# A change to a kernel

A Trainium2 kernel in Tile. Each change is traced through the code before it is run; then its result is given, and at the end why.

## The inputs

From the reference program:

~~~python
kernel_name = 'mk_conv_attn_hybrid_d2_conv_nchw384_2a8d00'
~~~

The reference program's inputs, by name, type and shape:

~~~text
x: float32 [8, 384, 32, 32]
L0_conv_qkv_w: float32 [384, 1152]
L0_conv_qkv_b: float32 [1152]
L0_conv_proj_w: float32 [384, 384]
L0_conv_proj_b: float32 [384]
L0_conv_mlp_w1: float32 [2, 192]
L0_conv_mlp_b1: float32 [192]
L0_conv_mlp_w2: float32 [192, 8]
L0_conv_mlp_b2: float32 [8]
L1_attn_qkv_w: float32 [1152, 384]
L1_attn_proj_w: float32 [384, 384]
L1_attn_proj_b: float32 [384]
L1_ffn_W1: float32 [1536, 384]
L1_ffn_b1: float32 [1536]
L1_ffn_W2: float32 [384, 1536]
L1_ffn_b2: float32 [384]
~~~

## The kernel

This version passes the check below. Parts that the changes do not touch are left out, as marked.

~~~python
from contextlib import ExitStack
import concourse.bass as bass
import concourse.tile as tile
from concourse import bass_isa, mybir
from concourse._compat import with_exitstack
from concourse.bass import ts
from concourse.masks import make_identity
F32 = mybir.dt.float32
F32R = mybir.dt.float32r
AF = mybir.ActivationFunctionType
ALU = mybir.AluOpType
AX = mybir.AxisListType
PSUM = bass.MemoryType.PSUM
DRAM = bass.MemoryType.DRAM
P = 128
QP = P // 2
B, C, IH, IW = 8, 384, 32, 32
N = IH * IW
KC = C // P
MT = N // P
HALF = 512
NH = N // HALF
H0, D0 = 8, 48
S0 = 64
NP0 = H0 // 2
NF0 = NP0 - 1
FR = D0 // NF0
HID = 192
HC = HID // 2
RW = 2 * IW - 1
NREL = RW * RW
QROWS = P // IW
GW = 2 * IH - QROWS
GROUPS = 32
H1, D1 = 6, 64
NP1 = H1 // 2
FF = 4 * C
FC = FF // P
# ... lines 39 to 42 left out
LAG = 2
class _Later:
    def __init__(self):
        self.due = []
    def after(self, steps, work):
        self.due.append([steps, work])
    def step(self):
# ... lines 50 to 66 left out
class _Shared:
    def __init__(self, tc, ctx):
# ... lines 69 to 73 left out
        self.ones = self.pool.tile([P, P], F32, tag="ones", name="ones")
        nc.gpsimd.memset(self.ones, 1.0)
    def mm2(self, name):
        return self.ps.tile([P, NH, HALF], F32, tag="p", name=name)
    def image(self, name):
        return self.pool.tile([P, KC, N], F32, tag="x", name=name)
    def weights(self, name):
        return self.pool.tile([P, KC * 3 * C], F32, tag="w", name=name)
class _Weights:
    def __init__(self, tc, ins, ready, shared):
        self.nc, self.ins, self.ready, self.shared = tc.nc, ins, ready, shared
    def load(self, here, mean):
        self.w = here.rearrange("p (k c) -> p k c", k=KC)
        self.mean = mean
        self.nc.scalar.dma_start(
            self.w, self.ins["L1_attn_qkv_wT"].rearrange("(k p) c -> p k c", p=P)
        )
# ... lines 91 to 95 left out
        for at in range(0, 3 * C, 2 * HALF):
# ... lines 97 to 106 left out
        for at, n, pm in self.sums:
# ... lines 108 to 121 left out
        self.nc, self.ready, self.x1, self.shared = tc.nc, ready, x1, shared
# ... lines 123 to 129 left out
def _layer0(tc, ins, x1, sums, shared, weights, beside):
# ... lines 131 to 133 left out
    kept = keep.enter_context(tc.tile_pool(name="a_kept", bufs=1, side="right"))
    with ExitStack() as ctx:
        const = ctx.enter_context(tc.tile_pool(name="a_const", bufs=1))
        qkp = ctx.enter_context(tc.tile_pool(name="a_qk", bufs=NP0))
        ep = ctx.enter_context(tc.tile_pool(name="a_e", bufs=9))
        small = ctx.enter_context(tc.tile_pool(name="a_small", bufs=2))
        dram = keep.enter_context(tc.tile_pool(name="a_dram", bufs=2, space=DRAM))
        mm2 = shared.mm2
        rsqrt = shared.rsqrt
        def etile(name, shape=(P, N)):
            return ep.tile(list(shape), F32, tag="e", name=name)
        def flat2(t):
            return t.rearrange("p h q -> p (h q)")
        later = _Later()
        over = kept.tile([P, 1], F32, tag="over", name="over")
        nc.gpsimd.memset(over, -1.0)
        SP = S0 - D0
        v = const.tile([P, MT, H0, S0], F32, tag="v", name="v")
        nc.gpsimd.memset(v, 1.0)
        def backwards(last, *dims):
            dims = [(1, n) if isinstance(n, int) else n for n in dims]
            return bass.AP(last.tensor, last.offset, [last.ap[0]] + [[-s, n] for s, n in dims])
# ... lines 156 to 162 left out
        b2 = const.tile([P, 1], F32, tag="b2", name="b2")
        nc.vector.memset(rel[:, QL:], 0.0)
        nc.vector.memset(w2, 0.0)
        nc.vector.memset(b2, 0.0)
        for r in range(2):
            src = ins["rel"]
            nc.scalar.dma_start(
                rel[r:P:QT, 0:QL], bass.AP(src.tensor, src.offset + r * NREL, [[QN, P // QT], [1, QL]])
            )
            src = ins["L0_conv_mlp_w1"]
            nc.scalar.dma_start(
                w1[r:P:QT], bass.AP(src.tensor, src.offset + r * HID, [[0, P // QT], [1, HID]])
            )
        def load_hidden_rest():
            with nc.allow_non_contiguous_dma(reason="a bias, once"):
                nc.scalar.dma_start(
                    w2[:, :, 0:H0], ins["L0_conv_mlp_w2"].rearrange("(k p) h -> p k h", p=HC)
                )
            for g in range(P // QT):
                nc.scalar.dma_start(b2[g * QT : g * QT + H0], ins["L0_conv_mlp_b2"].unsqueeze(1))
        table = dram.tile([H0, NREL], F32, tag="table", name="table", bufs=1)
        def load(b):
            t = shared.image(f"xn{b}")
            for k in range(KC):
                nc.sync.dma_start(t[:, k], x[b, ts(k, P)].rearrange("p h w -> p (h w)"))
            return t
        first = load(0)
        with nc.allow_non_contiguous_dma(reason="a bias, once"):
            nc.sync.dma_start(b1, ins["L0_conv_mlp_b1"].rearrange("(k p) -> p k", p=HC))
        grow = const.tile([P, H0, GW, IW], F32, tag="grow", name="grow")
        assert FR == S0 - D0
        both = shared.weights("w0")
        wqk = both[:, 0 : KC * 2 * C].rearrange(
            "p (k s h d) -> p k s h d", k=KC, s=2, d=S0
        )
        wv = both[:, KC * 2 * C :].rearrange("p (k c) -> p k c", k=KC)
        bqk = const.tile([P, 2, NF0], F32, tag="bqk", name="bqk")
        bv = const.tile([P, C], F32, tag="bv", name="bv")
        wp = kept.tile([P, NF0, C], F32, tag="wp", name="wp")
# ... lines 202 to 204 left out
        qkv_w, qkv_b = ins["L0_conv_qkv_w"], ins["L0_conv_qkv_b"]
        raw = grow.rearrange("p h w x -> p (h w x)")[:, 0 : KC * 2 * C].rearrange(
            "p (k s c) -> p k s c", k=KC, s=2
        )
        nc.sync.dma_start(
            raw.rearrange("p k s c -> p k (s c)"),
            qkv_w[:, 0 : 2 * C].rearrange("(k p) c -> p k c", p=P),
        )
        late = grow[:, H0 - 3 :].rearrange("p h w x -> p (h w x)")
        early = late[:, GW * IW : GW * IW + KC * 3 * C], late[:, 0 : 3 * C]
        def place_weights_qk():
            whole = 2 * NF0 * D0
            for s in range(2):
                nc.vector.tensor_copy(
                    wqk[:, :, s, :, 0:D0],
                    raw[:, :, s, 0:whole].rearrange("p k (h d) -> p k h d", d=D0),
                )
                for j in range(2):
                    at = whole + j * D0
                    nc.vector.tensor_copy(
                        wqk[:, :, s, j::2, D0:S0],
                        raw[:, :, s, at : at + D0].rearrange("p k (c d) -> p k c d", d=FR),
# ... lines 227 to 238 stand in the diff
                                    qkv_b.tensor, qkv_b.offset + s * C + at, [[1, n], [step, NF0]]
                                ),
                            )
        def load_weights_v_out():
            nc.scalar.dma_start(wv, qkv_w[:, 2 * C : 3 * C].rearrange("(k p) c -> p k c", p=P))
            nc.scalar.dma_start(bv, qkv_b[2 * C : 3 * C].partition_broadcast(P))
            pw = ins["L0_conv_proj_w"]
            for j in range(2):
                last = (2 * NF0 + j) * D0
                for row, n, at, step in (
                    (j * S0 + SP, D0, j * D0, 2 * D0),
                    (j * S0, FR, last, FR),
                ):
                    nc.scalar.dma_start(
                        wp[row : row + n],
                        bass.AP(
                            pw.tensor, pw.offset + at * C, [[C, n], [step * C, NF0], [1, C]]
                        ),
                    )
                nc.scalar.dma_start(wl[j * S0 + SP : (j + 1) * S0], pw[last : last + D0])
            with nc.allow_non_contiguous_dma(reason="a bias, once"):
# ... lines 260 to 270 stand in the diff
                            ph[0:HC, i], w1[g * QT : g * QT + 2, ts(k, HC)],
                            rel[g * QT : g * QT + 2, ts(r, HALF)], start=True, stop=True,
                        )
                    hid = etile(f"hid{r}{k}{a}", (HC, 2, HALF))
                    nc.scalar.activation(
                        hid.rearrange("p i q -> p (i q)"), ph[0:HC].rearrange("p i q -> p (i q)"),
                        AF.Gelu, bias=b1[:, k : k + 1],
                    )
                    hids[k, a] = hid
            return hids
        tiny = const.tile([P, 2], F32, tag="tiny", name="tiny")
# ... lines 282 to 287 stand in the diff
                        pb[ts(g, QT), 0], w2[:, k, :], hids[k, g // 2][:, g % 2],
# ... lines 289 to 295 stand in the diff
                nc.sync.dma_start(
                    table[:, NREL - at - n : NREL - at],
                    part[g * QT : g * QT + H0, HALF - n : HALF],
                )
        def grow_load(h, c, staged):
            run = (WR - 1) * RW + IW
            wide = oT[:, staged, 0 : WR * RW] if staged else etile(f"wide{h}_{c}", (P, WR * RW))
            for dy in range(QROWS):
                src = table[h : h + 1, :]
                at = src.offset + NREL - 1 - (WR * (c + 1) + QROWS - 2 - dy) * RW - 2 * (IW - 1)
                nc.sync.dma_start(
                    wide[ts(dy, IW), 0:run], bass.AP(src.tensor, at, [[1, IW], [1, run]])
                )
            return wide
        def grow_turn(h, c, wide):
            last = (WR - 1) * RW + IW - 1
            turned = backwards(wide[:, last : last + 1], (RW, WR), IW)
            if c % 2 == 0:
                nc.scalar.copy(grow[:, h, ts(c, WR), :], turned)
            else:
                nc.vector.tensor_copy(grow[:, h, ts(c, WR), :], turned)
        def group_norm(b, xn):
            stats = small.tile([P, KC, NH, 6], F32, tag="gst", name=f"gst{b}")
            there = dram.tile([C, NH * 6], F32, tag="there", name=f"there{b}")
            back = dram.tile([C, 2], F32, tag="back", name=f"back{b}")
            gs = small.tile([GROUPS, C // GROUPS * NH, 6], F32, tag="gs", name=f"gs{b}")
            mv = small.tile([GROUPS, 2], F32, tag="gmv", name=f"gmv{b}")
            of = small.tile([GROUPS, C // GROUPS, 2], F32, tag="gof", name=f"gof{b}")
            sc = small.tile([P, KC, 2], F32, tag="gsc", name=f"gsc{b}")
            def measure(k):
                for h in range(NH):
# ... lines 327 to 337 left out
            def scatter():
# ... lines 339 to 344 left out
                nc.gpsimd.tensor_copy(of, mv.unsqueeze(1).to_broadcast([GROUPS, C // GROUPS, 2]))
# ... lines 346 to 359 left out
        def project_qk(b, xn):
# ... lines 361 to 363 left out
            for pair in range(NF0):
                t = qk[pair]
                for s in range(2):
                    pq = mm2(f"pq{b}_{pair}_{s}")
                    for k in range(KC):
                        for h in range(NH):
# ... lines 370 to 377 left out
                    bias = bqk[:, s, pair : pair + 1]
                    if s == 0:
                        nc.vector.tensor_scalar(
                            t[:, s], flat2(pq), bias, D0**-0.5, ALU.add, ALU.mult
                        )
                    else:
                        nc.scalar.activation(t[:, s], flat2(pq), AF.Identity, bias=bias)
# ... lines 385 to 408 left out
        def scores(b, qk, u, weigh):
            pair, h, m2 = u
            s = [mm2(f"s{b}_{pair}_{h}_{m2}_{j}") for j in range(2)]
            for i in range(2):
                for c in range(2):
                    for j in range(2):
                        rows = slice(j * S0, j * S0 + D0)
# ... lines 416 to 434 left out
        def weigh(b, u, es):
            pair, h, m2 = u
            if m2 == 0:
                acc[b, pair] = mm2(f"o{b}_{pair}_{h}")
            po = acc[b, pair]
            for i in range(2):
                for r in range(2):
                    keys = ts(r, QP)
                    for j in range(2):
                        nc.tensor.matmul(
                            po[ts(j, S0), r], v[keys, 2 * m2 + i, 2 * pair + j, :],
                            es[j][keys, ts(i, HALF)], start=(m2 == 0 and i == 0),
                            stop=(m2 == MT // 2 - 1 and i == 1),
                        )
            if m2 < MT // 2 - 1:
                return None
            o = oT[:, pair, ts(h, HALF)]
            nc.scalar.copy(o, po[:, 0])
            def finish():
                nc.vector.tensor_add(o, po[:, 1], o)
                if h == NH - 1:
                    divide(b, pair)
            return finish
        def divide(b, pair):
            o = oT[:, pair]
            sd = dram.tile([2, N], F32, tag="sd", name=f"sd{b}_{pair}")
            rd = dram.tile([2, N], F32, tag="rd", name=f"rd{b}_{pair}")
            mine = sums[:, b, pair]
            inv = kept.tile([P, 2 * N // P], F32, tag="inv", name=f"inv{b}_{pair}", bufs=2)
            for j in range(2):
                nc.sync.dma_start(sd[j : j + 1], oT[j * S0 : j * S0 + 1, pair])
            with nc.allow_non_contiguous_dma(reason="sums"):
                nc.sync.dma_start(mine, sd.rearrange("j (p c) -> (j p) c", c=2 * N // P))
                nc.gpsimd.tensor_tensor(inv, mine, over.to_broadcast([P, 2 * N // P]), ALU.pow)
                nc.sync.dma_start(rd.rearrange("j (p c) -> (j p) c", c=2 * N // P), inv)
            rb = []
            def spread():
                rb.append(kept.tile([P, N], F32, tag="rb", name=f"rb{b}_{pair}"))
                for j in range(2):
                    nc.sync.dma_start(rb[0][ts(j, S0)], rd[j].partition_broadcast(S0))
                later.after(2, multiply)
            def multiply():
                nc.gpsimd.tensor_mul(o, o, rb[0])
                if b == B - 1:
                    if pair < NF0:
                        for j in range(2):
                            nc.gpsimd.memset(oT[j * S0 : j * S0 + SP, pair], 0.0)
                elif pair == NF0:
                    for c in range(NF0):
                        for j in range(2):
                            row = j * S0 + SP + c * FR
                            nc.sync.dma_start(
                                oT[j * S0 : j * S0 + SP, c], oT[row : row + FR, pair]
                            )
            later.after(2 if pair == NF0 else 3, spread)
        pps = {}
        def products(b, m, pairs):
            if (b, m) not in pps:
                pps[b, m] = mm2(f"pp{b}_{m}")
            for k in pairs:
                for h in range(NH):
                    nc.tensor.matmul(
                        pps[b, m][:, h], (wp[:, k] if k < NF0 else wl)[:, ts(m, P)],
                        oT[:, k, ts(h, HALF)],
                        start=(k == 0), stop=(k == (NF0 if b == B - 1 else NF0 - 1)),
                    )
        def residuals(b, temp):
            res = []
            for m in range(KC):
                res.append(temp(f"res{b}_{m}"))
                nc.sync.dma_start(res[m], x[b, ts(m, P)].rearrange("p h w -> p (h w)"))
            return res
        def project_out(b, res, pairs):
            for m in range(KC):
                products(b, m, pairs)
                nc.vector.scalar_tensor_tensor(
                    res[m], flat2(pps[b, m]), bp[:, m : m + 1], res[m], ALU.add, ALU.add
                )
                nc.sync.dma_start(x1[b][ts(m, P), :], res[m])
        units = [
            (pair, h, m2) for pair in range(NP0) for h in range(NH) for m2 in range(MT // 2)
        ]
        stages = group_norm(0, first)
        for stage in stages[:3]:
            stage()
        place_weights_qk()
        nc.scalar.activation(tiny[:, 1:2], tiny[:, 0:1], AF.Gelu)
# ... lines 522 to 534 stand in the diff
                for at, work in ((4, weights.subtract), (6, weights.heads)) for k in range(KC)
            ), (9, weights.store),
        ):
            later.after(at, work)
        parts = [(h, c) for h in range(H0) for c in range(4)]
        waiting = []
        def grow_loads(n, staged=None):
            for _ in range(n):
                part = parts.pop(0)
                waiting.append((*part, grow_load(*part, staged)))
        def grow_turns(n):
# ... lines 546 to 554 stand in the diff
        project_v(0, first)
        for b in range(B):
            held = []
            for i, u in enumerate(units):
                done = held.pop(0) if len(held) == LAG else None
                held.append(
                    (u, scores(b, qk, u, lambda: weigh(b, *done) if done else None))
                )
                if i == (8 if b == 0 else 1) and b + 1 < B:
                    xn = load(b + 1)
                    for at, stage in zip((5, 6, 7, 10, 13), group_norm(b + 1, xn)):
                        later.after(at, stage)
                if i == 3 and b > 0:
                    project_out(b - 1, residuals(b - 1, etile), range(NF0))
                if b == B - 1:
                    for at, work in beside:
                        if at == i:
                            work()
                later.step()
            if b + 1 < B:
                qk = project_qk(b + 1, xn)
            for done in held:
                finish = weigh(b, *done)
# ... lines 578 to 581 left out
        for m in range(KC):
            products(B - 1, m, range(NF0))
        later.finish()
    def load_rest(temp):
        rest.extend(residuals(B - 1, temp))
    def finish():
        project_out(B - 1, rest, range(NF0, NP0))
# ... lines 589 to 591 left out
def _range_check(tc, sums, flag, temp):
# ... lines 593 to 595 left out
    def over():
        good.append(temp("good"))
# ... lines 598 to 600 left out
    def worst():
        nc.vector.tensor_scalar(good[0], good[0], -1.0, 1.0, ALU.mult, ALU.add)
        bad.extend((temp("bad"), temp("worst")))
# ... lines 604 to 611 left out
def _layer0_shifted(tc, ins, x1):
    nc = tc.nc
    x = ins["x"]
    with ExitStack() as ctx:
        const = ctx.enter_context(tc.tile_pool(name="g_const", bufs=1))
# ... lines 617 to 622 left out
        wqk = const.tile([P, KC, 2, H0, S0], F32, tag="wqk", name="wqk")
# ... lines 624 to 632 left out
        for k in range(KC):
            for s in range(2):
                nc.sync.dma_start(
                    wqk[:, k, s, :, 0:D0],
                    qkv_w[ts(k, P), ts(s, C)].rearrange("p (h d) -> p h d", d=D0),
                )
        nc.sync.dma_start(wv, qkv_w[:, 2 * C : 3 * C].rearrange("(k p) c -> p k c", p=P))
        nc.sync.dma_start(bv, qkv_b[2 * C : 3 * C].partition_broadcast(P))
        for h in range(H0):
            rows = slice((h % 2) * S0, (h % 2) * S0 + D0)
            for s in range(2):
                at = s * C + h * D0
# ... lines 645 to 651 left out
        one = ctx.enter_context(tc.tile_pool(name="g_one", bufs=1))
        two = ctx.enter_context(tc.tile_pool(name="g_two", bufs=2))
        sp = ctx.enter_context(tc.tile_pool(name="g_s", bufs=4))
        small = ctx.enter_context(tc.tile_pool(name="g_small", bufs=4))
# ... lines 656 to 662 left out
        def load(b):
            t = xp.tile([P, KC, N], F32, tag="x", name="x")
            nc.sync.dma_start(t, x[bass.ds(b, 1)].rearrange("o (k p) h w -> p (o k) (h w)", p=P))
            return t
# ... lines 667 to 714 left out
        def project_qk(b, pair, xn):
            qk = two.tile([P, 2, N], F32, tag="qk", name=f"qk{pair}")
            for s in range(2):
                for h in range(NH):
# ... lines 719 to 726 left out
                    bias = bqk[:, s, pair : pair + 1]
# ... lines 728 to 734 left out
        def batch(b, xt):
# ... lines 736 to 738 left out
            oT = one.tile([P, NP0, N], F32, tag="oT", name=f"oT")
            qks, pts = {}, {}
            def scores(u):
# ... lines 742 to 747 left out
                rows = slice(j * S0, j * S0 + D0)
# ... lines 749 to 769 left out
            def weigh(u, e):
# ... lines 771 to 787 left out
                rows = slice(j * S0, (j + 1) * S0)
# ... lines 789 to 813 left out
def _relative_bias(tc, ins, grow):
    nc = tc.nc
    with ExitStack() as ctx:
        once = ctx.enter_context(tc.tile_pool(name="r_once", bufs=1))
        pool = ctx.enter_context(tc.tile_pool(name="r_pool", bufs=2))
        psum = ctx.enter_context(tc.tile_pool(name="r_psum", bufs=2, space=PSUM))
        dram = ctx.enter_context(tc.tile_pool(name="r_dram", bufs=1, space=DRAM))
# ... lines 821 to 824 left out
        b2 = once.tile([H0, 1], F32, tag="b2", name="b2")
# ... lines 826 to 832 left out
        for at in range(0, NREL, HALF):
            n = min(HALF, NREL - at)
            hid = pool.tile([HC, 2, HALF], F32, tag="hid", name=f"hid{at}")
            for k in range(2):
                ph = psum.tile([HC, HALF], F32, tag="ph", name=f"ph{at}_{k}")
# ... lines 838 to 841 left out
            pb = psum.tile([H0, HALF], F32, tag="pb", name=f"pb{at}")
# ... lines 843 to 862 left out
def _layer1(tc, ins, x1, out, shared, start, before=None, check=None):
    nc = tc.nc
    with ExitStack() as ctx:
        def pool(name, bufs):
            return ctx.enter_context(tc.tile_pool(name=name, bufs=bufs, reuse_waits="tile"))
# ... lines 868 to 871 left out
        small = pool("b_small", 2)
        dram = ctx.enter_context(tc.tile_pool(name="b_dram", bufs=2, space=DRAM))
        later = _Later()
        mm2 = shared.mm2
        rsqrt, ones = shared.rsqrt, shared.ones
        def wtile(name, shape=(P, N)):
            return work.tile(list(shape), F32, tag="w", name=name)
        def flat2(t):
            return t.rearrange("p h q -> p (h q)")
        def load(b):
            if b % 2 == 0:
                t = shared.image(f"bx{b}")
            else:
                t = xp.tile([P, KC, N], F32, tag="x", name=f"bx{b}")
            nc.sync.dma_start(t, x1[b].rearrange("(k p) n -> p k n", p=P))
            return t
# ... lines 888 to 903 left out
        b2 = per_partition("L1_ffn_b2")
# ... lines 905 to 943 left out
        def token_sums(name, xs, sqs):
            pst = mm2("ts" + name)
            for k in range(len(xs)):
                for i, s in enumerate((xs[k], sqs[k])):
                    for h in range(NH):
                        nc.tensor.matmul(
                            pst[ts(2 * i + h, 32), 0], ones[:, 0:32], s[:, ts(h, HALF)],
                            start=(k == 0), stop=(k == len(xs) - 1),
                        )
            rows = wtile("tr" + name, (P, HALF))
            nc.scalar.copy(rows, pst[:, 0])
            d = dram.tile([4, HALF], F32, tag="ts", name="td" + name)
            nc.sync.dma_start(d, rows[0:P:32])
            c = small.tile([P, 2, MT], F32, tag="tc", name="tc" + name)
            with nc.allow_non_contiguous_dma(reason="statistics"):
                nc.sync.dma_start(
                    c, bass.AP(d.tensor, d.offset, [[MT, P], [N, 2], [1, MT]])
                )
            return c
# ... lines 963 to 970 left out
        def project_qk(b, pair, s, xt, dst, sq, step=True, middle=None):
# ... lines 972 to 997 left out
        def head_sums(b, pair, sq, d):
            pst = mm2(f"hs{b}_{pair}")
# ... lines 1000 to 1005 left out
            rows = wtile(f"hr{b}_{pair}", (P, HALF))
# ... lines 1007 to 1039 left out
        def project_v(b, xt, m2, c=None, copy=nc.vector.tensor_copy):
# ... lines 1041 to 1058 left out
        def sign_weights(name, weights, chunks, size):
            raw = []
            mine = small.tile([P, NG], F32, tag="mine", name=f"mine{name}")
            mean = small.tile([P, NG], F32, tag="mean", name=f"mean{name}")
            def load():
                for g in range(NG):
                    raw.append(wtile(f"raw{name}{g}", (P, chunks, size)))
                    nc.sync.dma_start(
                        raw[g], ins[name].rearrange("(k p) c -> p k c", p=P)[:, :, ts(g, size)]
                    )
            def total(g):
                nc.vector.tensor_reduce(mine[:, g : g + 1], raw[g], AX.XY, ALU.add)
            def means():
                pm = mm2(f"gm{name}")
                nc.tensor.matmul(pm[:, 0, 0:NG], ones, mine, start=True, stop=True)
                nc.vector.tensor_scalar_mul(mean, pm[:, 0, 0:NG], -1.0 / (size * chunks * P))
            def sign(g):
                w = weights()
                nc.scalar.activation(
                    w[:, :, ts(g, size)], raw[g], AF.Sign, bias=mean[:, g : g + 1]
# ... lines 1079 to 1081 left out
            return load, total, means, sign
        acc, total, folded = {}, {}, {}
        def scores(b, qk, kc, u, weigh):
            pair, h, m2 = u
            s = [mm2(f"s{b}_{pair}_{h}_{m2}_{j}") for j in range(2)]
            for i in range(2):
                for c in range(2):
                    for j in range(2):
                        rows = ts(j, D1)
                        nc.tensor.matmul(
                            s[j][ts(c, QP), i],
                            qk[pair, 1][rows, ts(4 * m2 + 2 * i + c, QP)],
                            qk[pair, 0][rows, ts(h, HALF)], start=True, stop=True,
# ... lines 1095 to 1097 left out
            for j in range(2):
                e = wtile(f"e{b}_{pair}_{h}_{m2}_{j}")
# ... lines 1100 to 1104 left out
                es.append(e)
            if finish is not None:
                finish[0]()
            for j, e in enumerate(es):
                if m2 == 0:
                    total[j] = e
                elif m2 == 1:
                    t = wtile(f"t{b}_{pair}_{h}_{j}")
# ... lines 1113 to 1116 left out
                if m2 == MT // 2 - 1:
                    if h == 0:
                        folded[pair, j] = wtile(f"f{b}_{pair}_{j}")
                    t = total[j]
                    nc.vector.tensor_add(
                        folded[pair, j][:, ts(h, HALF)], t[:, 0:HALF], t[:, HALF:N]
# ... lines 1123 to 1126 left out
        def weigh(b, oT, u, es):
            pair, h, m2 = u
            if m2 == 0:
                acc[pair] = mm2(f"o{b}_{pair}_{h}")
            po = acc[pair]
            for i in range(2):
                for r in range(2):
                    keys = ts(r, QP)
                    for j in range(2):
                        at = pair * P + j * D1
                        nc.tensor.matmul(
                            po[ts(j, D1), r], v[keys, 2 * m2 + i, at : at + D1],
                            es[j][keys, ts(i, HALF)], start=(m2 == 0 and i == 0),
                            stop=(m2 == MT // 2 - 1 and i == 1),
                        )
            if m2 < MT // 2 - 1:
                return None
            o = oT[:, pair, ts(h, HALF)]
            return (
                lambda: nc.scalar.copy(o, po[:, 0]),
                lambda: nc.vector.tensor_add(o, po[:, 1], o),
            )
# ... lines 1149 to 1167 stand in the diff
                nc.sync.dma_start(sd, rows[0:P:32])
                nc.sync.dma_start(inv, spread(sd))
            def invert():
# ... lines 1171 to 1182 stand in the diff
            for h in range(NH):
                for j in range(2):
                    nc.tensor.matmul(
                        pst[ts(j, D1), h], ones[:, 0:D1], folded[pair, j][:, ts(h, HALF)],
                        start=True, stop=True,
                    )
            rb = room.tile([P, N], F32, tag="rb", name=f"rb{b}_{pair}")
            for h in range(NH):
                cols = ts(h, HALF)
                nc.vector.reciprocal(rb[:, cols], pst[:, h])
                nc.vector.tensor_mul(oT[:, pair, cols], oT[:, pair, cols], rb[:, cols])
        def project_out(b, oT, xt, then, between=None, parts=1):
            pps = []
            for pairs in (range(NP1 - 1), range(NP1 - 1, NP1)):
                if between is not None and NP1 - 1 in pairs:
                    between()
                for m in range(KC):
                    if len(pps) <= m:
                        pps.append(mm2(f"pp{b}_{m}"))
                    for h in range(NH):
                        for k in pairs:
                            nc.tensor.matmul(
                                pps[m][:, h], wp[:, k, ts(m, P)], oT[:, k, ts(h, HALF)],
                                start=(k == 0), stop=(k == NP1 - 1),
                            )
                    if NP1 - 1 in pairs:
                        for i in range(parts if m == KC - 1 else 1):
                            n = N // (parts if m == KC - 1 else 1)
                            cols = ts(i, n)
                            nc.vector.scalar_tensor_tensor(
                                xt[:, m, cols], flat2(pps[m])[:, cols], bp[:, m : m + 1],
# ... lines 1214 to 1216 left out
        def store(b, xt, k, cols=slice(0, N)):
# ... lines 1218 to 1220 left out
        def layer_norm(b, xt, c):
            high = wide.tile([P, KC, N], F32R, tag="o", name=f"un{b}")
            parts = []
            token_stats(f"f{b}", c)
            nc.gpsimd.tensor_mul(c[:, 0], c[:, 0], c[:, 1])
            r = dram.tile([2, N], F32, tag="lr", name=f"lr{b}")
            with nc.allow_non_contiguous_dma(reason="statistics"):
                nc.sync.dma_start(bass.AP(r.tensor, r.offset, [[MT, P], [N, 2], [1, MT]]), c)
            shift, scale = wtile(f"ls{b}"), wtile(f"lc{b}")
            nc.sync.dma_start(scale, r[1].partition_broadcast(P))
            nc.sync.dma_start(shift, r[0].partition_broadcast(P))
            un = [wtile(f"un{b}_{k}") for k in range(KC)]
            def scaled(k):
                nc.vector.tensor_mul(un[k], xt[:, k], scale)
            def shifted(k):
                nc.vector.tensor_sub(un[k], un[k], shift)
                nc.scalar.copy(high[:, k], un[k])
            def low(k):
                t = work.tile([P, N], F32R, tag="w", name=f"lun{b}_{k}")
                nc.vector.tensor_sub(t, un[k], high[:, k].bitcast(F32))
                parts.append((high[:, k], t))
# ... lines 1242 to 1250 left out
            return parts, begin, finish
        def largest(name, parts):
            mine = small.tile([P, 1], F32, tag="qm", name="qm" + name)
            nc.vector.tensor_reduce(mine, parts, AX.X, ALU.max)
            top = small.tile([P, 1], F32, tag="qt", name="qt" + name)
# ... lines 1256 to 1261 left out
        def evict(y, py, bias, parts, m, engine):
            if engine is nc.scalar:
                nc.scalar.activation(y, flat2(py), AF.Identity, bias=bias[:, m : m + 1])
            else:
                nc.vector.tensor_scalar_add(y, flat2(py), bias[:, m : m + 1])
            nc.vector.tensor_reduce(
                parts[:, m : m + 1], y, AX.X, ALU.max, apply_absolute_value=True
            )
        def feed_forward_1(b, un, between):
            y1, py = [], {}
            parts = small.tile([P, FC], F32, tag="parts1", name=f"parts1_{b}")
# ... lines 1273 to 1312 left out
        def feed_forward_2(b, supply, between, xt):
            py = [mm2(f"y2p{b}_{m}") for m in range(KC)]
            def products(k, m):
                for i in range(2):
                    for h in range(NH):
                        nc.tensor.matmul(
                            py[m][:, h], w2[:, k, ts(m, P)], supply.parts[k][i][:, ts(h, HALF)],
                            start=(k == 0 and i == 0), stop=(k == FC - 1 and i == 1),
                        )
            for k in range(FC):
# ... lines 1323 to 1328 left out
                later.step()
# ... lines 1330 to 1334 left out
            parts = small.tile([P, KC], F32, tag="parts2", name=f"parts2_{b}")
            for m in range(KC):
                evict(y2[:, m], py[m], b2, parts, m, nc.vector if m == 1 else nc.scalar)
            top = largest(f"2_{b}", parts)
# ... lines 1339 to 1346 left out
            for k in range(KC):
                later.after(k + 1, lambda k=k: add(k))
        def head_rows(b):
            return dram.tile([NP1, 8, HALF], F32, tag="hs", name=f"hd{b}")
        def attention_inputs(b, xt, rest=(), sums=None):
# ... lines 1352 to 1355 left out
            tk = token_sums(f"a{b}", *sums)
            def head(pair, *steps):
                head_sums(b, pair, sq, d)
                normalise_qk(b, pair, qk, d, kc, steps)
            for pair in range(NP1):
                for s in range(2):
                    project_qk(b, pair, s, xt, qk, sq)
                    if (pair, s) == (0, 1):
                        token_stats(f"a{b}", tk)
                    if s == 0 and pair > 0:
                        head(pair - 1, *((3, 3) if pair == 1 else (5, 4)))
            for work in rest:
                work()
                later.step()
            for m2 in range(MT // 2):
                project_v(b, xt, m2, tk)
            head(NP1 - 1, 4, 4)
            return qk, kc
        def kc_tile(b):
            return small.tile([P, NP1, 2, MT], F32, tag="kc", name=f"kc{b}")
        units = [
            (pair, h, m2) for pair in range(NP1) for h in range(NH) for m2 in range(MT // 2)
        ]
        xt = first
        for name, weights, shape, at, totals, means, signs in (
            ("L1_ffn_W1T", lambda: w1, (KC, FF // NG), 2, (5, 5, 5, 6, 6), 8, (9, 9, 9, 10, 10)),
            ("L1_ffn_W2T", lambda: w2, (FC, C // NG), 7, (10, 11, 12, 13, 14), 16, (17, 18, 19, 22, 23)),
        ):
            stages = sign_weights(name, weights, *shape)
            later.after(at, stages[0])
            later.after(means, stages[2])
            for g in range(NG):
                later.after(totals[g], lambda g=g, stages=stages: stages[1](g))
                later.after(signs[g], lambda g=g, stages=stages: stages[3](g))
        later.after(1, rest_of_pools)
        qk, kc = attention_inputs(0, xt)
        behind = None
        for b in range(B):
            assert B // NG == 1
            ffn, more = b < NG, b + 1 < B
            oT = None
            if b == 1 and check is not None:
                for i, stage in enumerate(check(wtile)):
                    later.after(2 * i + 5, stage)
            held = []
            for i, u in enumerate(units):
                done = held.pop(0) if len(held) == LAG else None
# ... lines 1403 to 1410 stand in the diff
                        behind()
                        behind = None
                    oT = wide.tile([P, KC, N], F32, tag="o", name=f"oT{b}")
                    ahead = load(b + 1) if more else None
                    if more:
                        *ahead_sums, stages = fold(f"a{b + 1}", ahead)
                        for at, stage in zip((13, 14, 15, 19, 20), stages):
                            later.after(at - i, stage)
            if not more:
                for done in held:
                    weigh_last(b, oT, done)
                later.finish()
                divide_last(b, oT, NP1 - 1)
                project_out(b, oT, xt, lambda m, cols: store(b, xt, m, cols), parts=NH)
                break
            if not ffn:
# ... lines 1427 to 1433 stand in the diff
                behind = lambda b=b, oT=oT, xt=xt: project_out(
                    b, oT, xt, lambda m, _: store(b, xt, m)
                )
            else:
                nqk, sq, d, nkc = {}, {}, head_rows(b + 1), kc_tile(b + 1)
                def project(pair, s, step=True, middle=None):
                    return project_qk(b + 1, pair, s, ahead, nqk, sq, step, middle)
                def normalise(pair, *steps):
                    normalise_qk(b + 1, pair, nqk, d, nkc, steps)
# ... lines 1443 to 1449 stand in the diff
                two = wtile(f"two{b}")
                nc.vector.tensor_add(two, xt[:, 0], xt[:, 1])
# ... lines 1452 to 1463 stand in the diff
                take()
                later.step()
                head_sums(b + 1, 0, sq, d)
                take = project(1, 1, step=False)
                normal()
                take()
                def between_1(m):
                    if m == 2:
                        normalise(0, 5, 2)
                    elif m == 4:
                        head_sums(b + 1, 1, sq, d)
                        normalise(1, 5, 3)
                y1, top = feed_forward_1(b, un, between_1)
                project(2, 0)
                quant_scale(top)
                supply = Supply(b, y1, top)
                supply.gelu(0)
                supply.gelu(1)
                supply.split(0)
                project(2, 1, step=False)()
                supply.split(1)
                supply.gelu(2)
                project_v(b + 1, ahead, MT // 2 - 1, copy=nc.scalar.copy)
                def between_2(k):
# ... lines 1488 to 1490 left out
                    elif k == 4:
                        token_stats(f"a{b + 1}", tk)
                    elif k > 4 and (k - 5) % 2 == 0:
                        scale_v(tk, (k - 5) // 2)
# ... lines 1495 to 1497 left out
def tile_conv_attn_hybrid(ctx: ExitStack, tc: tile.TileContext, ins, out):
    dram = ctx.enter_context(tc.tile_pool(name="x1", bufs=1, space=DRAM))
    x1 = dram.tile([B, C, N], F32, tag="x1", name="x1")
    ready = dram.tile([P, KC * 3 * C], F32, tag="ready", name="ready")
# ... lines 1502 to 1504 left out
    with ExitStack() as main, tc.manual_schedule():
        shared = _Shared(tc, main)
        start = _Start(tc, ready, x1, shared)
        before = _layer0(
            tc, ins, x1, sums, shared, _Weights(tc, ins, ready, shared),
            [(5, start.load_weights), (6, start.load_image)],
        )
        _layer1(
            tc, ins, x1, out, shared, start, before,
# ... lines 1514 to 1516 left out
    with tc.If(out_of_range > 0):
        _layer0_shifted(tc, ins, x1)
        with ExitStack() as again, tc.manual_schedule():
            shared = _Shared(tc, again)
            start = _Start(tc, ready, x1, shared)
            start.load_weights()
            start.load_image()
            _layer1(tc, ins, x1, out, shared, start)
# ... lines 1525 to 1557 left out
~~~

## The check

Each version is built for the chip and then run in the instruction-level simulator with its race detector on. The run must end, and the outputs must be finite and agree with the reference within bounds. A version can fail by a data race, a semaphore race, a deadlock, NaN or inf, wrong values, a read of memory that it has not written, or a refusal by the build. The simulator fills memory that was never written with NaN and refuses most reads of bytes that still belong to an earlier tile. Tile gives a tile its slot at its first write; tiles of one tag take their slots in the order in which the code first writes them, while other ready work may be reordered; a deadlock over slots is found when the kernel is built. The race detector takes semaphore waits and drains, with what follows from them, as order. Queue order serves between TensorE's matmuls and transposes, except in the row-tile case below; on another engine it does not order a compute instruction's write after an earlier compute instruction's read, whatever the distance. It also counts as data races, when nothing orders them, two engines on one PSUM bank and 32-partition quadrant, reads included; two matmuls from different row tiles of one tiling mode into one bank and quadrant; and two Pool instructions in which different Q7 cores both read or both write the same 16 partitions, the cores being counted from each operand's start partition. A wait on an engine's compute instruction covers its earlier compute instructions. Most reads of SBUF or PSUM bytes last written under another tensor's name are refused, padding included.

## Change 1, to the kernel above

~~~diff
--- before.py
+++ after.py
@@ -227,12 +227,12 @@
                     )
         def load_bias_qk():
             with nc.allow_non_contiguous_dma(reason="a bias, once"):
-                for j in range(2):
-                    for row, n, at, step in (
-                        (j * S0, D0, j * D0, 2 * D0),
-                        (j * S0 + D0, FR, (2 * NF0 + j) * D0, FR),
-                    ):
-                        for s in range(2):
+                for s in range(2):
+                    for j in range(2):
+                        for row, n, at, step in (
+                            (j * S0, D0, j * D0, 2 * D0),
+                            (j * S0 + D0, FR, (2 * NF0 + j) * D0, FR),
+                        ):
                             nc.scalar.dma_start(
                                 bqk[row : row + n, s],
                                 bass.AP(
@@ -260,11 +260,18 @@
                 nc.scalar.dma_start(bp, ins["L0_conv_proj_b"].rearrange("(k p) -> p k", p=P))
         oT = kept.tile([P, NP0, N], F32, tag="oT", name="oT")
         WR = GW // 4
+        def stir(bank, n):
+            for _ in range(n):
+                nc.tensor.matmul(
+                    bank.rearrange("p (a b) -> p a b", b=P), shared.ones,
+                    shared.ones.unsqueeze(1).to_broadcast([P, HALF // P, P]), start=True, stop=True,
+                )
         def hidden(r):
             hids = {}
             for k in range(2):
                 for a in range(2):
                     ph = mm2(f"ph{r}{k}{a}")
+                    stir(ph[:, 0], 1 if r or k or a else 7)
                     for i in range(2):
                         g = 2 * a + i
                         nc.tensor.matmul(
@@ -282,6 +289,7 @@
         nc.gpsimd.memset(tiny, 0.0)
         def table_part(r, hids):
             pb = mm2(f"pb{r}")
+            stir(pb[:, 1], 1)
             for k in range(2):
                 for g in range(P // QT):
                     nc.tensor.matmul(
@@ -289,7 +297,12 @@
                         start=(k == 0), stop=(k == 1),
                     )
             part = etile(f"part{r}", (P, HALF))
-            nc.vector.tensor_scalar_add(backwards(part[:, HALF - 1 : HALF], HALF), pb[:, 0], b2)
+            turned = backwards(part[:, HALF - 1 : HALF], HALF)
+            if r == 0:
+                nc.vector.tensor_scalar_add(turned, pb[:, 0], b2)
+            else:
+                stir(pb[:, 1], 2)
+                nc.scalar.activation(turned, pb[:, 0], AF.Identity, bias=b2)
             for g in range(P // QT):
                 at = g * QN + r * HALF
                 n = min(HALF, (QN if g < P // QT - 1 else QL) - r * HALF)
@@ -522,13 +535,13 @@
         load_hidden_rest()
         hids = [hidden(r) for r in range(2)]
         stages[3]()
-        weights.load(*early)
+        for r in range(2):
+            table_part(r, hids[r])
         load_bias_qk()
         nc.scalar.activation(tiny[:, 1:2], tiny[:, 0:1], AF.Exp)
+        weights.load(*early)
         load_weights_v_out()
         stages[4](nc.vector)
-        for r in range(2):
-            later.after(1, lambda r=r: table_part(r, hids[r]))
         for at, work in (
             (2, weights.add), (3, weights.means), (4, weights.take), *(
                 (at + k, lambda k=k, work=work: work(k))
@@ -546,9 +559,12 @@
             for _ in range(n):
                 grow_turn(*waiting.pop(0))
         for i, n in enumerate((3, 3, 3, 3, 2, 2, 2, 2)):
-            later.after(i + 3 + (i > 3), lambda n=n: grow_turns(n))
-            later.after(i + 1, lambda n=n: grow_loads(n))
-        for i in range(len(parts) - 20):
+            later.after(i + 2 + (i > 3), lambda n=n: grow_turns(n))
+            if i == 0:
+                grow_loads(n)
+            else:
+                later.after(i, lambda n=n: grow_loads(n))
+        for i in range(4 * H0 - 20):
             later.after(i + 11, lambda: grow_turns(1))
             later.after(i + 8, lambda i=i: grow_loads(1, 1 + i % NF0))
         qk = project_qk(0, first)
@@ -1149,19 +1165,22 @@
         def weigh_last(b, oT, done):
             for finish in weigh(b, oT, *done) or ():
                 finish()
-        def divide(b, oT, pair, steps=(2, 2)):
-            pst = mm2(f"sum{b}_{pair}")
-            for h in range(NH):
-                for j in range(2):
-                    nc.tensor.matmul(
-                        pst[ts(2 * j + h, 32), 0], ones[:, 0:32], folded[pair, j][:, ts(h, HALF)],
-                        start=True, stop=True,
-                    )
-            rows = wtile(f"sr{b}_{pair}", (P, HALF))
-            nc.scalar.copy(rows, pst[:, 0])
-            sd = dram.tile([4, HALF], F32, tag="sd", name=f"sd{b}_{pair}")
-            rd = dram.tile([2, N], F32, tag="rd", name=f"rd{b}_{pair}")
-            inv = small.tile([P, 2 * N // P], F32, tag="inv", name=f"inv{b}_{pair}")
+        def divide(b, oT, pairs, steps=(2, 2)):
+            n = len(pairs)
+            name = f"{b}_{pairs[0]}"
+            pst = mm2(f"sum{name}")
+            for i, pair in enumerate(pairs):
+                for h in range(NH):
+                    for j in range(2):
+                        nc.tensor.matmul(
+                            pst[ts(2 * j + h, 32), i], ones[:, 0:32],
+                            folded[pair, j][:, ts(h, HALF)], start=True, stop=True,
+                        )
+            rows = wtile(f"sr{name}", (P, n * HALF))
+            nc.scalar.copy(rows, flat2(pst[:, 0:n]))
+            sd = dram.tile([4, n * HALF], F32, tag=f"sd{n}", name=f"sd{name}")
+            rd = dram.tile([4, n * HALF], F32, tag=f"rd{n}", name=f"rd{name}")
+            inv = small.tile([P, n * 2 * N // P], F32, tag=f"inv{n}", name=f"inv{name}")
             def spread(t):
                 return t.rearrange("a q -> (a q)").rearrange("(p c) -> p c", p=P)
             with nc.allow_non_contiguous_dma(reason="sums"):
@@ -1171,12 +1190,23 @@
                 nc.vector.reciprocal(inv, inv)
                 with nc.allow_non_contiguous_dma(reason="sums"):
                     nc.sync.dma_start(spread(rd), inv)
+                use(0)
+            def use(i):
+                pair = pairs[i]
                 rb = room.tile([P, N], F32, tag="rb", name=f"rb{b}_{pair}")
                 for j in range(2):
-                    nc.sync.dma_start(rb[ts(j, D1)], rd[j].partition_broadcast(D1))
-                later.after(
-                    steps[1], lambda: nc.vector.tensor_mul(oT[:, pair], oT[:, pair], rb)
-                )
+                    nc.sync.dma_start(
+                        rb[ts(j, D1)].rearrange("p (h q) -> p h q", h=NH),
+                        bass.AP(
+                            rd.tensor, rd.offset + (2 * j * n + i) * HALF,
+                            [[0, D1], [n * HALF, NH], [1, HALF]],
+                        ),
+                    )
+                def multiply():
+                    nc.vector.tensor_mul(oT[:, pair], oT[:, pair], rb)
+                    if i + 1 < n:
+                        use(i + 1)
+                later.after(steps[1], multiply)
             later.after(steps[0], invert)
         def divide_last(b, oT, pair):
             pst = mm2(f"sum{b}_{pair}")
@@ -1403,8 +1433,8 @@
                 held.append(
                     (u, scores(b, qk, kc, u, lambda: weigh(b, oT, *done) if done else None))
                 )
-                if done and done[0][1:] == (NH - 1, MT // 2 - 1):
-                    divide(b, oT, done[0][0])
+                if done and done[0] == (NP1 - 2, NH - 1, MT // 2 - 1):
+                    divide(b, oT, range(NP1 - 1))
                 later.step()
                 if i == 3:
                     if behind is not None:
@@ -1427,7 +1457,7 @@
                 def last(i, b=b, oT=oT, held=held):
                     weigh_last(b, oT, held[i])
                     if i == 1:
-                        divide(b, oT, NP1 - 1, (2, 4))
+                        divide(b, oT, [NP1 - 1], (2, 4))
                 nqk, nkc = attention_inputs(
                     b + 1, ahead, [lambda: last(0), lambda: last(1)], ahead_sums
                 )
@@ -1443,7 +1473,7 @@
                 for i in range(2):
                     project_v(b + 1, ahead, i)
                     weigh_last(b, oT, held[i])
-                divide(b, oT, NP1 - 1, (1, 1))
+                divide(b, oT, [NP1 - 1], (1, 1))
                 project_v(b + 1, ahead, 2)
                 fsq, fc = [], []
                 project_out(b, oT, xt, lambda m, _: fsq.append(square(f"f{b}", xt, m)), later.step)
@@ -1452,12 +1482,13 @@
                 nc.vector.tensor_add(fsq[0], fsq[0], fsq[1])
                 project(
                     0, 0,
-                    middle=lambda: fc.append(
-                        token_sums(f"f{b}", (xt[:, KC - 1], two), (fsq[KC - 1], fsq[0]))
-                    ),
-                )
+                    middle=lambda: fc.extend((
+                        token_sums(f"f{b}", (xt[:, KC - 1], two), (fsq[KC - 1], fsq[0])),
+                        token_sums(f"a{b + 1}", *ahead_sums),
+                    )),
+                )
+                tk = fc[1]
                 un, begin, normal = layer_norm(b, xt, fc[0])
-                tk = token_sums(f"a{b + 1}", *ahead_sums)
                 project(0, 1)
                 take = project(1, 0, step=False)
                 begin()
~~~

### Trace

1. The diff in order.
 - `load_bias_qk`: loops reordered; the same slices of `bqk` are written.
 - `stir`: new matmuls of `shared.ones` into one PSUM bank; called in `hidden` on `ph[:, 0]` and in `table_part` on `pb[:, 1]`.
 - `table_part`: for r=1 the eviction moves from VectorE to ScalarE.
 - `table_part` calls move from `later.after(1)` to straight after `stages[3]()`; `weights.load(*early)` moves below `load_bias_qk` and the Exp call.
 - `grow_loads`/`grow_turns` come one step earlier, the first load at once; `len(parts)` becomes `4 * H0`.
 - `divide` takes several pairs: `pst` both banks, `rows`, `sd{n}`, `rd{n}`, `inv{n}`, chained `use`/`multiply`.
 - The call sites change; `token_sums(f"a{b + 1}")` moves into `middle`.

2. `bqk`: for j, s and the two row ranges (0..47, 48..63, plus 64j) the twelve-argument pattern is unchanged and the targets are disjoint. Order does not matter.

3. Is `stir` legal? The output `bank.rearrange("p (a b) -> p a b", b=P)` is [128,4,128], 512 fp32, one 2 KiB bank. The stationary operand is [128,128]; the moving one is [128,1,128] broadcast to [128,4,128]. Both are SBUF fp32, filled by `nc.gpsimd.memset(self.ones, 1.0)` in `_Shared`, before `_layer0` starts. The tracked dependency supplies the wait.

4. Does `stir` collide in `ph[:, 0]`? The hidden matmul takes K=2 rows at partition `g * QT`. With a, i in 0..1, g runs 0..3, so QT is 32 and these are 32-row tiles; i=0 writes bank 0, i=1 bank 1. The stir uses all 128 rows. The hazard counted is two different row tiles of one tiling mode in one bank and quadrant; a full-array matmul is another mode, and the Trainium skill's PSUM page keeps that warning to row tiles too. Inside one `ph`, each bank receives one row tile only. The later matmul has `start=True`, which clears the written bits of its quadrants and overwrites, so no ones-sum of 128 survives in rows 0..95, and Gelu reads `ph[0:HC]`, 96 rows. Partitions 96..127 are never read.

5. `pb`: stir writes bank 1, the w2 products write bank 0 in column tiles of 32. For r=1 two more stirs go to bank 1 while ScalarE reads `pb[:, 0]`: different banks, no collision. The slot is released only after all accessors, so the next user of bank 1 follows the stirs.

6. The ScalarE eviction: `nc.scalar.activation(turned, pb[:, 0], AF.Identity, bias=b2)` reads PSUM and writes SBUF fp32 with step -1 over 512 elements from column 511, the view VectorE wrote before. `b2` is memset, then partly loaded by `load_hidden_rest()`, which runs earlier. `part[g*32 : g*32+8]` is stored afterwards. Values equal the former add.

7. Slots of tag "e" (9): `rel` and the 8 hid tiles take all nine, part0 takes the one `rel` frees after the hidden matmuls, part1 needs one of r=0's hids, freed by the matmuls of `table_part(0)`, earlier in PE order. The three immediate `wide` tiles take the other freed r=0 hids or later ones. `grow_loads(3)` stands after both `table_part` calls, so the rows of `table` are written in code order first, with a tracked wait on DRAM.

8. Do turns outrun loads? Loads: 3 at once, then 3,3,3,2,2,2,2 at steps 1..7. Turns at 2,3,4,5,7,8,9,10. At step 2 turn 0 was queued before load 2, so six are waiting, three leave, three enter. Step 6 reaches 2+2+2=6. Twenty turns end at step 10; staged turns begin at 11 with loads from 8. `4 * H0 - 20` is 12, needed because three parts are already popped; `len(parts)` would now be 29-20=9. No pop from an empty list.

9. Does an earlier `grow_turn` overwrite staged weights? `raw` covers 2304 elements, heads 0 and 1, and `place_weights_qk()` reads it before any step. `early` covers 0..1151 and 1920..5375 of heads 5..7. Part 20, head 5, is turned at step 11; `weights.store` runs at 9. Those writes come after the reads in code order.

10. `divide` with n=2: column tile `ts(2*j+h, 32)` of bank i receives pair i, so all four quadrants of both banks are written before `nc.scalar.copy(rows, flat2(pst[:, 0:n]))`. `rows[0:P:32]` gives sd[2j+h, i*512+q], shape [4,1024]. Spread: 4096/128 = 32 columns; `n * 2 * N // P` = 2*2048/128 = 32. The read starts at (2j*2+i)*512, h step 1024, q step 1: middle case j=1, i=0, h=1 gives 2048+1024=3072, row 3 column 0, correct. With n=1, j=1 starts at 1024, the old `rd[1]`. Tags differ by n, so shapes do not mix.

11. Are oT pairs 0 and 1 divided before projection? `done[0] == (1, 1, 3)` is unit 15, met at i=17. Counting n as the n-th step call, invert runs at i=18, the first multiply at 20, the second at 22; units end at 23. All three paths project after that. `_Later.step` is left out; one extra step per link would move the second multiply past 23, though the paths printed step further or finish. `use(1)` writes `rb` only after multiply 0, so even one slot suffices. `finish` for unit 15 runs inside `scores`, before the multiply.

12. Does keeping `folded[0, j]` until i=17 exhaust tag "w"? Two more tiles live over units 9..17: about 6 es, 2 running totals, 4 folded, plus the next image's sums and, for b=0, the late raw tiles. The size of `work` is left out, so the total cannot be formed; the feed-forward part holds many such tiles, apparently at least twelve `y1`. This stays the open risk.

13. The moved `token_sums`: `ahead_sums` come from stages queued at i=3, the last around i=20, before this code. Tag "tc" in `small` has 2 slots: the `f` and `a` statistics; the previous ones were last read earlier. DRAM "ts" comes from a pool opened with `bufs=2`. The two `pst` tiles are each freed by their own ScalarE copy. `fc[0]` and `fc[1]` keep the order, and `tk = fc[1]` is set after `project(0, 0)` has been called with that `middle`.

14. Space: `inv2` adds 2*128 bytes per partition before padding; small.

15. No fault follows from the printed lines. The riskiest new access is the stir into `ph[:, 0]`, closed by the differing tiling mode and `start=True`; the longer life of `folded` could deadlock but nothing printed shows it. The forecast is a pass.

Verdict before the run: it passes the check (chance of passing: 77 in 100).

### Result

The version passed the check. It also gave the right result on a Trainium2 chip.

## Why change 1 passed

A near version read memory that it had not written, or went out of bounds:

~~~text
RuntimeError: Attempt to read data for sbuf tensor grow_115 (id: 18) accessed memory that's partially uninitialized
~~~

From that version to this one:

~~~diff
--- before.py
+++ after.py
@@ -565,5 +565,5 @@
             else:
                 later.after(i, lambda n=n: grow_loads(n))
-        for i in range(len(parts) - 20):
+        for i in range(4 * H0 - 20):
             later.after(i + 11, lambda: grow_turns(1))
             later.after(i + 8, lambda i=i: grow_loads(1, 1 + i % NF0))
~~~

The near version breaks at the part count. `parts` holds 8 × 4 = 32 entries. The eight groups load 3+3+3+3+2+2+2+2 = 20, and the last 12 need single trips.

The change now calls `grow_loads(n)` at once for `i == 0`. Three entries are therefore popped before the final loop's range is evaluated, and `len(parts) - 20` would be 29 - 20 = 9. `4 * H0 - 20` stays 12, so every part is loaded and turned. Before the change all loads were deferred, so `len(parts)` was still 32 there.

The near version differs only in that range and was refused on a read of `grow_115`. With 9 trips, head 7 would lack parts c = 1, 2, 3.

"Partially" fits the code. `early` staged weights up to element 5375 of the 5760 in `late`, which leaves the last 384 elements of head 7 never written. The message does not name the instruction; the reader is likely in the score code, in lines that are left out. The deciding rule comes from the stated check and the message: most reads of unwritten SBUF memory are refused, this one included.

The trace in hindsight. The forecast was right. Step 8 decided it: it counted three parts already popped, 9 trips under `len(parts)` and 12 under `4 * H0 - 20`, which is exactly the near version's fault. Step 15 nevertheless named the stir into `ph[:, 0]` as the riskiest access.

Step 2 is false in "the twelve-argument pattern": the three loops issue 2 × 2 × 2 = 8 transfers with one unchanged two-dimension access pattern, `[[1, n], [step, NF0]]`.

Steps 11 and 12 rested on left-out lines: the body of `_Later.step` and the size of `work`; "apparently at least twelve" is a guess there. The pass settles both doubts, the second multiply's timing and the longer life of `folded`, for this version.

To carry over. When a deferred call that pops from a list is made immediate, check every later expression that takes the list's length at setup time, and recount that all entries are still processed.
